# A change to a kernel

A Trainium2 kernel in raw Bass. Each change is traced through the code before it is run; then its result is given, and at the end why.

## The inputs

From the reference program:

~~~python
kernel_name = 'mk_adj_preln_d1_adj_r2_39692c'
_drawn_inputs = setup_inputs
def setup_inputs(seed: int=0):
    np.random.seed(seed)
    _w = jnp.asarray
    def _rec_inputs():
        import jax
        import jax.numpy as jnp
        _gk = jax.random.key(seed)
        x = -0.001547 + 1.001 * jax.random.normal(jax.random.fold_in(_gk, 1), (64, 128, 128), jnp.float32)
        _w = (1.0 + jnp.arange(128, dtype=jnp.float32)) ** (-0.5)
        _w = _w / _w.mean()
        _pij = jnp.clip(0.125 * _w[:, None] * _w[None, :], 0.0, 1.0)
        _a = jax.random.uniform(jax.random.fold_in(_gk, 2), (64, 128, 128)) < _pij
        _a = jnp.logical_or(_a, jnp.swapaxes(_a, -1, -2))
        _a = jnp.logical_or(_a, jnp.eye(128, dtype=bool))
        _af = _a.astype(jnp.float32)
        _af = _af * jax.random.uniform(jax.random.fold_in(_gk, 3), (64, 128, 128), jnp.float32, 0.05, 4.99997)
        adj = _af
        return (x, adj)
    x, adj = _rec_inputs()
    def _L0_gnn_setup():
        import jax, jax.numpy as jnp
        import numpy as np
        B, N, NAB, NF, NG = (8, 128, 128, 128, 64)
        CUTOFF = 5.0
        LN2 = float(np.log(2.0))
        def ssp(x):
            return jax.nn.softplus(x) - LN2
        key = jax.random.key(seed)
        ks = jax.random.split(key, 12)
        r = jax.random.normal(ks[0], (B, N, NAB), dtype=jnp.float32)
        e = jax.random.uniform(ks[1], (B, N, N), dtype=jnp.float32) * CUTOFF
        A = (jax.random.uniform(ks[2], (B, N, N)) < 0.3).astype(jnp.float32)
        s = 0.05
        W1 = jax.random.normal(ks[3], (NF, NG), dtype=jnp.float32) * s
        b1 = jnp.zeros((NF,), jnp.float32)
        W2 = jax.random.normal(ks[4], (NF, NF), dtype=jnp.float32) * s
        b2 = jnp.zeros((NF,), jnp.float32)
        Wa = jax.random.normal(ks[5], (NF, NAB), dtype=jnp.float32) * s
        Wd1 = jax.random.normal(ks[6], (NAB, NF), dtype=jnp.float32) * s
        bd1 = jnp.zeros((NAB,), jnp.float32)
        Wd2 = jax.random.normal(ks[7], (NAB, NAB), dtype=jnp.float32) * s
        bd2 = jnp.zeros((NAB,), jnp.float32)
        return {'r': r, 'e': e, 'A': A, 'W1': W1, 'b1': b1, 'W2': W2, 'b2': b2, 'Wa': Wa, 'Wd1': Wd1, 'bd1': bd1, 'Wd2': Wd2, 'bd2': bd2}
    _L0_gnn_all = _L0_gnn_setup()
    _L0_gnn_in = {k: v for k, v in _L0_gnn_all.items() if k in ('W1', 'b1', 'W2', 'b2', 'Wa', 'Wd1', 'bd1', 'Wd2', 'bd2')}
    del _L0_gnn_all
    return {'x': x, 'adj': adj, 'L0_gnn_W1': _L0_gnn_in['W1'], 'L0_gnn_b1': _L0_gnn_in['b1'], 'L0_gnn_W2': _L0_gnn_in['W2'], 'L0_gnn_b2': _L0_gnn_in['b2'], 'L0_gnn_Wa': _L0_gnn_in['Wa'], 'L0_gnn_Wd1': _L0_gnn_in['Wd1'], 'L0_gnn_bd1': _L0_gnn_in['bd1'], 'L0_gnn_Wd2': _L0_gnn_in['Wd2'], 'L0_gnn_bd2': _L0_gnn_in['bd2']}
def setup_inputs(seed=0):
    import zlib
    import numpy as np
    out = dict(_drawn_inputs(seed))
    spreads = {'L0_gnn_b1': (0.0, 0.1),
     'L0_gnn_b2': (0.0, 0.1),
     'L0_gnn_bd1': (0.0, 0.346),
     'L0_gnn_bd2': (0.0, 0.1)}
    factors = {}
    for name, (base, spread) in spreads.items():
        noise = np.random.default_rng([zlib.crc32(name.encode()), seed]).standard_normal(out[name].shape)
        drawn = base * np.exp(spread * noise) if base else spread * noise
        out[name] = jnp.asarray(drawn.astype(out[name].dtype))
    for name, factor in factors.items():
        out[name] = (out[name] * factor).astype(out[name].dtype)
    return out
~~~

## The kernel

This version passes the check below.

~~~python
import numpy as np
import concourse.bass as bass
from concourse import mybir
from contextlib import ExitStack
B, N, F, M = 64, 128, 128, 64
P = 128
ROWS_PER_TILE = 8
TILES = N // ROWS_PER_TILE
GROUPS = 4
ROWS = N // GROUPS
HALF = GROUPS * N
QUARTERS = 4
QT = TILES // QUARTERS
CUTOFF = 5.0
OFFSETS = np.arange(M, dtype=np.float32) * np.float32(CUTOFF / (M - 1))
WIDTH = OFFSETS[1] - OFFSETS[0]
COEFF = float(np.float32(-0.5) / (WIDTH * WIDTH))
LN2 = 0.6931471805599453
EXP_CEILING = 2.0 ** 60
SAFE_Z = 40.0
EPS = 1e-5
SLOT_Y, SLOT_HIDDEN, SLOT_X, SLOT_RF, SLOT_OUT = 2, 4, 10, 12, 14
SLOTS = [SLOT_Y, SLOT_HIDDEN, SLOT_X, SLOT_RF, SLOT_OUT]
STEP_STATS, STEP_NORM = 5, 7
STEP_EXP, STEP_CEILING, STEP_LN, STEP_SOFTPLUS = 5, 7, 9, 11
STEP_B2 = 3
FIRST_SLOTS = 2
def gnn_kernel(nc, x_t, adj_t, dist_rows, w1, w1_t, w2_t, wa_t, wd1_t, wd2_t, b1, b2, bd1, bd2,
               neg_offsets, selectors, identity, out_t):
    fp32 = mybir.dt.float32
    bf16 = mybir.dt.bfloat16
    fp32r = mybir.dt.float32r
    ALU = mybir.AluOpType
    ACT = mybir.ActivationFunctionType
    AX = mybir.AxisListType.X
    ctx = ExitStack()
    with ctx:
        def sb(name, shape, dt=fp32):
            return ctx.enter_context(nc.sbuf_tensor(name, shape, dt))
        def ps(name, shape):
            return ctx.enter_context(nc.psum_tensor(name, shape, fp32))
        def sem(name):
            return ctx.enter_context(nc.semaphore(name))
        w1_nat = sb("w1_nat", [P, M])
        w1_abs = sb("w1_abs", [P, M])
        w1_sb = sb("w1_sb", [P, F])
        w1_high = sb("w1_high", [P, F], fp32r)
        w1_low = sb("w1_low", [P, F], fp32r)
        w2_sb = sb("w2_sb", [P, F])
        wa_sb = sb("wa_sb", [P, F])
        wd1_sb = sb("wd1_sb", [P, F])
        wd2_sb = sb("wd2_sb", [P, F])
        b1_col = sb("b1_col", [P, 1])
        b1_shift = sb("b1_shift", [P, 1])
        bd1_col = sb("bd1_col", [P, 1])
        b2_all = sb("b2_all", [P, F])
        bd2_all = sb("bd2_all", [P, F])
        offs_col = sb("offs_col", [P, 1])
        half_col = sb("half_col", [P, 1])
        power_col = sb("power_col", [P, 1])
        sel_sb = sb("sel_sb", [3 * ROWS, TILES, P], bf16)
        ident = sb("ident", [P, P])
        z_bound = sb("z_bound", [P, 2])
        z_most = sb("z_most", [1, 1])
        z_safe = sb("z_safe", [1, 1], mybir.dt.int32)
        x_sb = sb("x_sb", [P, 2, F])
        adj_sb = sb("adj_sb", [P, 2, N])
        dist_in = sb("dist_in", [ROWS, 2, HALF])
        dist_rest = sb("dist_rest", [ROWS, HALF])
        dist_mid = sb("dist_mid", [ROWS, HALF], bf16)
        dist3 = sb("dist3", [3 * ROWS, 2, HALF], bf16)
        diag = sb("diag", [P, N, ROWS])
        stats = sb("stats", [P, 6])
        mean_var = sb("mean_var", [P, 2])
        var_eps = sb("var_eps", [P, 1])
        rstd = sb("rstd", [P, 1])
        xn = sb("xn", [P, F])
        xnt = sb("xnt", [P, N])
        rf = sb("rf", [P, 2, F])
        rf_b2 = sb("rf_b2", [P, F])
        x_bd2 = sb("x_bd2", [P, 4, F])
        y_sb = sb("y_sb", [P, F])
        yt = sb("yt", [P, N])
        zd = sb("zd", [P, N])
        soft_d = sb("soft_d", [P, N])
        hd = sb("hd", [P, N])
        out_sb = sb("out_sb", [P, F])
        sq = sb("sq", [P, 2, HALF])
        gauss = sb("gauss", [P, 2, HALF])
        parts = sb("parts", [P, 2, 2, HALF], fp32r)
        soft = sb("soft", [P, 2, 2 * HALF])
        h = sb("h", [P, 2, 2 * HALF])
        msg = sb("msg", [P, 4, 2, HALF])
        z_ps = ps("z_ps", [P, 2, 2 * HALF])
        dist_ps = ps("dist_ps", [P, HALF])
        filt_ps = ps("filt_ps", [P, 2, HALF])
        y_ps = ps("y_ps", [P, HALF])
        slot_ps = dist_ps[:, 0:P]
        first_ps = filt_ps[:, 0, 0:P]
        bound_ps = filt_ps[0:1, 1, 0:P]
        weights_in = sem("weights_in")
        batch_in = sem("batch_in")
        cleared = sem("cleared")
        own_step = sem("own_step")
        bound_ready = sem("bound_ready")
        bound_row = sem("bound_row")
        flag_set = sem("flag_set")
        diag_zeroed = sem("diag_zeroed")
        diag_set = sem("diag_set")
        dist_split = sem("dist_split")
        dist_ready = sem("dist_ready")
        sq_done = sem("sq_done")
        gauss_done = sem("gauss_done")
        high_done = sem("high_done")
        parts_done = sem("parts_done")
        z_ready = sem("z_ready")
        exp_done = sem("exp_done")
        clamp_done = sem("clamp_done")
        ln_done = sem("ln_done")
        h_done = sem("h_done")
        filt_ready = sem("filt_ready")
        msg_done = sem("msg_done")
        summed = sem("summed")
        y_done = sem("y_done")
        slot_ready = sem("slot_ready")
        slot_done = sem("slot_done")
        mean_done = sem("mean_done")
        var_ready = sem("var_ready")
        rstd_done = sem("rstd_done")
        xn_done = sem("xn_done")
        rf_b2_done = sem("rf_b2_done")
        soft_d_exp = sem("soft_d_exp")
        soft_d_cut = sem("soft_d_cut")
        soft_d_ln = sem("soft_d_ln")
        hd_done = sem("hd_done")
        out_written = sem("out_written")
        FILT_CREDIT, MSG_CREDIT, Y_CREDIT, OUT_CREDIT = 2, 8, 1, 32
        def slot_count(b, slot):
            return FIRST_SLOTS + len(SLOTS) * b + SLOTS.index(slot) + 1
        block = ctx.enter_context(nc.Block())
        LOADS = 16 * 3
        @block.sync
        def _(sp):
            def load(b, buf):
                sp.dma_start(dist_in[:, buf, :], dist_rows[:, b, :]).then_inc(batch_in, 16)
                sp.dma_start(x_sb[:, buf, :], x_t[:, b, :]).then_inc(batch_in, 16)
                sp.dma_start(adj_sb[:, buf, :], adj_t[:, b, :]).then_inc(batch_in, 16)
            def store(b, count):
                sp.wait_ge(slot_done, count)
                sp.dma_start(out_t[:, b, :], out_sb[:, :]).then_inc(out_written, 16)
            sp.sem_inc(out_written, OUT_CREDIT)
            load(0, 0)
            for dst, src in ((offs_col, neg_offsets), (w1_nat, w1), (w1_sb[0:M, :], w1_t), (w1_sb[M:2 * M, :], w1_t),
                             (b1_col, b1), (ident, identity), (sel_sb, selectors), (wa_sb, wa_t), (w2_sb, w2_t),
                             (b2_all, b2.partition_broadcast(P)), (bd2_all, bd2.partition_broadcast(P)),
                             (wd1_sb, wd1_t), (wd2_sb, wd2_t), (bd1_col, bd1)):
                sp.dma_start(dst[:], src).then_inc(weights_in, 16)
            sp.wait_ge(batch_in, LOADS)
            load(1, 1)
            sp.wait_ge(dist_split, 2)
            load(2, 0)
            with sp.Fori(1, B - 2) as b:
                sp.wait_ge(dist_split, b + 2)
                load(b + 2, b % 2)
                store(b - 1, slot_count(b, SLOT_OUT))
            for b in range(B - 2, B + 1):
                store(b - 1, slot_count(b, SLOT_OUT) if b < B else slot_count(B, SLOT_HIDDEN) + 1)
            sp.wait_ge(out_written, OUT_CREDIT + 16 * B)
        WEIGHTS = 16 * 14
        @block.gpsimd
        def _(pool):
            def split(b, buf):
                src = dist_in[:, buf, :]
                nc.gpsimd.tensor_copy(dist3[0:ROWS, buf, :], src)
                pool.drain()
                nc.gpsimd.tensor_tensor(dist_rest[:, :], src, dist3[0:ROWS, buf, :], ALU.subtract)
                pool.drain()
                nc.gpsimd.tensor_copy(dist_mid[:, :], dist_rest[:, :])
                pool.drain()
                nc.gpsimd.tensor_copy(dist3[ROWS:2 * ROWS, buf, :], dist_mid[:, :])
                nc.gpsimd.tensor_tensor(dist3[2 * ROWS:3 * ROWS, buf, :], dist_rest[:, :], dist_mid[:, :],
                                        ALU.subtract)
                pool.drain().then_inc(dist_split, 1)
            def set_diag(b, q):
                r = ROWS // QUARTERS
                blocks = diag[:, :, :].rearrange("p (c r) s -> p c (r s)", c=GROUPS)
                first = q * r * (ROWS + 1)
                to = blocks[:, :, first:first + (r - 1) * (ROWS + 1) + 1:ROWS + 1]
                a = adj_sb[:, b % 2, :].rearrange("p (c r) -> p c r", c=GROUPS)[:, :, q * r:(q + 1) * r]
                nc.gpsimd.tensor_tensor(to, a, a, ALU.mult).then_inc(diag_set, 1)
            def norm_help(b):
                nc.gpsimd.tensor_tensor(x_bd2[:, b % 4, :], x_sb[:, b % 2, :], bd2_all[:, :], ALU.add)
                pool.wait_ge(var_ready, b + 1)
                nc.gpsimd.tensor_tensor(rstd[:, :], var_eps[:, :], power_col[:, :], ALU.pow).then_inc(rstd_done, 1)
            def rf_by_b2(b, count):
                pool.wait_ge(slot_done, count)
                nc.gpsimd.tensor_tensor(rf_b2[:, :], rf[:, b % 2, :], b2_all[:, :], ALU.mult).then_inc(rf_b2_done, 1)
            pool.wait_ge(batch_in, LOADS)
            split(0, 0)
            nc.gpsimd.memset(diag[:, :, :], 0.0).then_inc(diag_zeroed, 1)
            pool.wait_ge(weights_in, WEIGHTS)
            pool.wait_ge(cleared, 4)
            norm_help(0)
            pool.wait_ge(diag_zeroed, 1)
            for q in range(QUARTERS):
                set_diag(0, q)
            rf_by_b2(0, FIRST_SLOTS)
            with pool.Fori(0, B) as b:
                with pool.If(b < B - 1):
                    pool.wait_ge(batch_in, LOADS * (b + 2))
                    split(b + 1, (b + 1) % 2)
                with pool.Else():
                    pool.sem_inc(dist_split, 1)
                for q in range(QUARTERS):
                    if q == 1:
                        norm_help(b + 1)
                    if q == 3:
                        rf_by_b2(b + 1, slot_count(b, SLOT_RF))
                    pool.wait_ge(summed, MSG_CREDIT + 2 * TILES * b + 2 * QT * (q + 1))
                    set_diag(b + 1, q)
        @block.vector
        def _(dve):
            dve.sem_inc(msg_done, FILT_CREDIT)
            dve.sem_inc(y_done, Y_CREDIT)
            nc.vector.memset(y_sb[:, :], 0.0).then_inc(cleared, 1)
            nc.vector.memset(x_bd2[:, 3, :], 0.0).then_inc(cleared, 1)
            nc.vector.memset(power_col[:, :], -0.5).then_inc(cleared, 1)
            nc.vector.memset(half_col[:, :], 0.5).then_inc(cleared, 1)
            def norm_stats(b):
                nc.vector.bn_stats(stats[:, :], x_sb[:, b % 2, :])
                dve.drain()
                nc.vector.bn_aggr(mean_var[:, :], stats[:, :]).then_inc(mean_done, 1)
                dve.wait_ge(mean_done, b + 1)
                nc.vector.tensor_scalar(var_eps[:, :], mean_var[:, 1:2], EPS, None, ALU.add).then_inc(var_ready, 1)
            def normalise(b):
                dve.wait_ge(rstd_done, b + 1)
                nc.vector.tensor_scalar(xn[:, :], x_sb[:, b % 2, :], mean_var[:, 0:1], rstd[:, 0:1],
                                        ALU.subtract, ALU.mult).then_inc(xn_done, 1)
            def take_x(src, count):
                dve.wait_ge(slot_ready, count)
                nc.vector.tensor_scalar(xnt[:, :], src, 0.0, None, ALU.max).then_inc(slot_done, 1)
            def take_rf(b, src, count):
                dve.wait_ge(slot_ready, count)
                nc.vector.tensor_copy(rf[:, b % 2, :], src).then_inc(slot_done, 1)
            def take_y(count):
                dve.wait_ge(slot_ready, count)
                nc.vector.tensor_copy(yt[:, :], slot_ps).then_inc(slot_done, 1)
            def take_hidden(count):
                dve.wait_ge(slot_ready, count)
                nc.vector.tensor_scalar(zd[:, :], slot_ps, bd1_col[:, 0:1], None, ALU.add).then_inc(slot_done, 1)
            def cut_hidden(turn):
                dve.wait_ge(soft_d_exp, turn)
                nc.vector.tensor_scalar(soft_d[:, :], soft_d[:, :], EXP_CEILING, None, ALU.min).then_inc(soft_d_cut, 1)
            def softplus_hidden(turn):
                dve.wait_ge(soft_d_ln, turn)
                nc.vector.scalar_tensor_tensor(out=hd[:, :], in0=zd[:, :], scalar=-LN2, in1=soft_d[:, :],
                                               op0=ALU.add, op1=ALU.max).then_inc(hd_done, 1)
            def take_out(b, count, written):
                dve.wait_ge(slot_ready, count)
                dve.wait_ge(out_written, written)
                nc.vector.tensor_tensor(out_sb[:, :], slot_ps, x_bd2[:, b % 4, :], ALU.add).then_inc(slot_done, 1)
            def slot(b, n):
                if n == SLOT_Y:
                    take_y(slot_count(b, n))
                if n == SLOT_HIDDEN:
                    take_hidden(slot_count(b, n))
                if n == SLOT_X:
                    take_x(slot_ps, slot_count(b, n))
                if n == SLOT_RF:
                    take_rf(b + 1, slot_ps, slot_count(b, n))
                if n == SLOT_OUT:
                    take_out(b + 3, slot_count(b, n), 16 * b + 16)
            def between(b, n):
                if n == STEP_STATS:
                    dve.wait_ge(dist_split, b + 2)
                    norm_stats(b + 1)
                if n == STEP_NORM:
                    normalise(b + 1)
                if n == STEP_CEILING:
                    cut_hidden(b + 1)
                if n == STEP_SOFTPLUS:
                    softplus_hidden(b + 1)
            def clamp(tile, buf):
                dve.wait_ge(exp_done, tile + 1)
                nc.vector.tensor_scalar(soft[:, buf, :], soft[:, buf, :], EXP_CEILING, None, ALU.min).then_inc(clamp_done, 1)
            def split_high(tile, buf):
                dve.wait_ge(gauss_done, tile + 1)
                for u in range(2):
                    own_half = slice(u * M, (u + 1) * M)
                    nc.vector.tensor_copy(parts[own_half, buf, u, :], gauss[own_half, buf, :]).then_inc(high_done, 1)
            def split_low(tile, buf):
                for u in range(2):
                    own_half, other = slice(u * M, (u + 1) * M), slice((1 - u) * M, (2 - u) * M)
                    dve.wait_ge(high_done, 2 * tile + u + 1)
                    last = nc.vector.tensor_tensor(parts[other, buf, u, :], gauss[own_half, buf, :],
                                                   parts[own_half, buf, u, :].bitcast(fp32), ALU.subtract)
                last.then_inc(parts_done, 1)
            def messages(t, b, n):
                buf = n % 4
                slot(b, n)
                for u in range(2):
                    if u == 1:
                        split_high(t + 3, (n + 1) % 2)
                    dve.wait_ge(filt_ready, 2 * t + u + 1)
                    dve.wait_ge(summed, 2 * t + u + 1)
                    nc.vector.tensor_tensor(msg[:, buf, u, :].rearrange("p (c f) -> p c f", c=GROUPS),
                                            filt_ps[:, u, :].rearrange("p (c f) -> p c f", c=GROUPS),
                                            rf[:, b % 2, None, :].broadcast_to([P, GROUPS, F]),
                                            ALU.mult).then_inc(msg_done, 1)
            def take_sum(b):
                dve.wait_ge(summed, MSG_CREDIT + 2 * TILES * (b + 1))
                nc.vector.tensor_copy(y_sb[:, :], y_ps[:, 0:F]).then_inc(y_done, 1)
            steps = [0]
            def own(instruction):
                steps[0] += 1
                instruction.then_inc(own_step, 1)
                dve.wait_ge(own_step, steps[0])
            dve.wait_ge(batch_in, LOADS)
            norm_stats(0)
            dve.wait_ge(weights_in, WEIGHTS)
            own(nc.vector.tensor_copy(w1_high[:, :], w1_sb[:, :]))
            own(nc.vector.tensor_tensor(w1_low[:, :], w1_sb[:, :], w1_high[:, :].bitcast(fp32), ALU.subtract))
            own(nc.vector.scalar_tensor_tensor(out=w1_abs[:, :], in0=w1_nat[:, :], scalar=-1.0, in1=w1_nat[:, :],
                                               op0=ALU.mult, op1=ALU.max))
            own(nc.vector.scalar_tensor_tensor(out=z_bound[:, 1:2], in0=b1_col[:, :], scalar=-1.0, in1=b1_col[:, :],
                                               op0=ALU.mult, op1=ALU.max))
            own(nc.vector.tensor_reduce(z_bound[:, 0:1], w1_abs[:, :], AX, ALU.add))
            nc.vector.tensor_tensor(z_bound[:, 0:1], z_bound[:, 0:1], z_bound[:, 1:2], ALU.add).then_inc(bound_ready, 1)
            own(nc.vector.tensor_scalar(b1_shift[:, :], b1_col[:, :], -LN2, None, ALU.add))
            dve.wait_ge(bound_row, 1)
            own(nc.vector.tensor_reduce(z_most[:, :], bound_ps, AX, ALU.max))
            nc.vector.tensor_scalar(z_safe[:, :], z_most[:, :], SAFE_Z, None, ALU.is_le).then_inc(flag_set, 1)
            split_high(0, 0)
            split_low(0, 0)
            split_high(1, 1)
            split_low(1, 1)
            normalise(0)
            take_x(first_ps, 1)
            take_rf(0, first_ps, 2)
            dve.wait_ge(z_ready, 1)
            split_high(2, 0)
            split_low(2, 0)
            dve.wait_ge(flag_set, 1)
            safe = dve.value_load(z_safe[0:1, 0:1], min_val=0, max_val=1)
            with dve.If(safe > 0):
                with dve.Fori(0, B) as b:
                    for n in range(TILES):
                        t = b * TILES + n
                        messages(t, b, n)
                        split_low(t + 3, (n + 1) % 2)
                        between(b, n)
                    take_sum(b)
            with dve.Else():
                clamp(0, 0)
                with dve.Fori(0, B) as b:
                    for n in range(TILES):
                        t = b * TILES + n
                        buf = n % 2
                        dve.wait_ge(ln_done, t + 1)
                        nc.vector.scalar_tensor_tensor(out=h[:, buf, :], in0=z_ps[:, buf, :], scalar=b1_shift[:, 0:1],
                                                       in1=soft[:, buf, :], op0=ALU.add, op1=ALU.max).then_inc(h_done, 1)
                        clamp(t + 1, 1 - buf)
                        messages(t, b, n)
                        split_low(t + 3, 1 - buf)
                        between(b, n)
                    take_sum(b)
            take_y(slot_count(B, SLOT_Y))
            take_hidden(slot_count(B, SLOT_HIDDEN))
            cut_hidden(B + 1)
            softplus_hidden(B + 1)
            take_out(B - 1, slot_count(B, SLOT_HIDDEN) + 1, 16 * B + 16)
        @block.scalar
        def _(act):
            def square(tile, buf):
                act.wait_ge(dist_ready, tile + 1)
                nc.scalar.activation(sq[:, buf, :], dist_ps[:, :], ACT.Square, bias=offs_col[:, 0:1]).then_inc(sq_done, 1)
            def gaussians(tile, buf):
                act.wait_ge(sq_done, tile + 1)
                nc.scalar.activation(gauss[:, buf, :], sq[:, buf, :], ACT.Exp, scale=COEFF).then_inc(gauss_done, 1)
            def exp_z(tile, buf):
                act.wait_ge(z_ready, tile + 1)
                nc.scalar.activation(soft[:, buf, :], z_ps[:, buf, :], ACT.Exp, bias=b1_col[:, 0:1]).then_inc(exp_done, 1)
            def exp_hidden(count):
                act.wait_ge(slot_done, count)
                nc.scalar.activation(soft_d[:, :], zd[:, :], ACT.Exp).then_inc(soft_d_exp, 1)
            def ln_hidden(turn):
                act.wait_ge(soft_d_cut, turn)
                nc.scalar.activation(soft_d[:, :], soft_d[:, :], ACT.Ln, bias=half_col[:, 0:1],
                                     scale=0.5).then_inc(soft_d_ln, 1)
            def between(b, n):
                if n == STEP_EXP:
                    exp_hidden(slot_count(b, SLOT_HIDDEN))
                if n == STEP_LN:
                    ln_hidden(b + 1)
            nc.scalar.preload_act_table_set("natural_log_exp_and_others")
            act.wait_ge(cleared, 4)
            act.wait_ge(weights_in, WEIGHTS)
            square(0, 0)
            gaussians(0, 0)
            square(1, 1)
            gaussians(1, 1)
            act.wait_ge(parts_done, 1)
            square(2, 0)
            gaussians(2, 0)
            act.wait_ge(flag_set, 1)
            safe = act.value_load(z_safe[0:1, 0:1], min_val=0, max_val=1)
            exp_z(0, 0)
            with act.If(safe > 0):
                with act.Fori(0, B) as b:
                    for n in range(TILES):
                        t = b * TILES + n
                        buf = n % 2
                        act.wait_ge(exp_done, t + 1)
                        nc.scalar.activation(h[:, buf, :], soft[:, buf, :], ACT.Ln, bias=half_col[:, 0:1],
                                             scale=0.5).then_inc(h_done, 1)
                        square(t + 3, 1 - buf)
                        exp_z(t + 1, 1 - buf)
                        gaussians(t + 3, 1 - buf)
                        between(b, n)
            with act.Else():
                with act.Fori(0, B) as b:
                    for n in range(TILES):
                        t = b * TILES + n
                        buf = n % 2
                        act.wait_ge(clamp_done, t + 1)
                        nc.scalar.activation(soft[:, buf, :], soft[:, buf, :], ACT.Ln, bias=half_col[:, 0:1],
                                             scale=0.5).then_inc(ln_done, 1)
                        square(t + 3, 1 - buf)
                        exp_z(t + 1, 1 - buf)
                        gaussians(t + 3, 1 - buf)
                        between(b, n)
            exp_hidden(slot_count(B, SLOT_HIDDEN))
            ln_hidden(B + 1)
        @block.tensor
        def _(pe):
            def broadcast(tile, n, parity):
                nc.tensor.matmul(dist_ps[:, :], sel_sb[:, n, :], dist3[:, parity, :], start=True, stop=True).then_inc(dist_ready, 1)
            def filter1(tile, buf):
                pe.wait_ge(parts_done, tile + 1)
                for w, first in ((w1_high, True), (w1_low, False)):
                    for u in range(2):
                        last = nc.tensor.matmul(z_ps[:, buf, u * HALF:(u + 1) * HALF], w[:, :], parts[:, buf, u, :],
                                                start=first, stop=not first)
                last.then_inc(z_ready, 1)
            def filter2(t, b, n, buf):
                pe.wait_ge(h_done, t + 1)
                for u in range(2):
                    if u == 1:
                        if n in SLOTS:
                            pe.wait_ge(slot_done, slot_count(b, n))
                        else:
                            pe.wait_ge(sq_done, t + 4)
                        if n + 4 == TILES:
                            pe.wait_ge(dist_split, b + 2)
                        broadcast(t + 4, (n + 4) % TILES, (b + (n + 4) // TILES) % 2)
                    pe.wait_ge(msg_done, 2 * t + u + 1)
                    for c in range(GROUPS):
                        k = u * HALF + c * N
                        last = nc.tensor.matmul(filt_ps[:, u, c * F:(c + 1) * F], h[:, buf, k:k + N], w2_sb[:, :],
                                                start=True, stop=True)
                    last.then_inc(filt_ready, 1)
            def add_up(t, n):
                for u in range(2):
                    pe.wait_ge(msg_done, FILT_CREDIT + 2 * t + u + 1)
                    for c in range(GROUPS):
                        last = nc.tensor.matmul(y_ps[c * ROWS:(c + 1) * ROWS, 0:F], diag[:, c * ROWS + 2 * n + u, :],
                                                msg[:, n % 4, u, c * F:(c + 1) * F],
                                                start=n == 0 and u == 0, stop=n == TILES - 1 and u == 1)
                    last.then_inc(summed, 1)
            def add_b2(b):
                pe.wait_ge(rf_b2_done, b + 1)
                pe.wait_ge(diag_set, QUARTERS * (b + 1))
                blocks = diag[:, :, :].rearrange("p (c r) s -> p c (r s)", c=GROUPS)
                for c in range(GROUPS):
                    nc.tensor.matmul(y_ps[c * ROWS:(c + 1) * ROWS, 0:F], blocks[:, c, 0:ROWS * ROWS:ROWS + 1],
                                     rf_b2[:, :], start=False, stop=False)
            def transpose_y():
                nc.tensor.transpose(slot_ps, y_sb[:, :], ident[:, :]).then_inc(slot_ready, 1)
            def hidden(count):
                pe.wait_ge(slot_done, count)
                nc.tensor.matmul(slot_ps, wd1_sb[:, :], yt[:, :], start=True, stop=True).then_inc(slot_ready, 1)
            def transpose_x(b, to):
                pe.wait_ge(xn_done, b + 1)
                nc.tensor.transpose(to, xn[:, :], ident[:, :]).then_inc(slot_ready, 1)
            def project(to, count):
                pe.wait_ge(slot_done, count)
                nc.tensor.matmul(to, xnt[:, :], wa_sb[:, :], start=True, stop=True).then_inc(slot_ready, 1)
            def output(turn):
                pe.wait_ge(hd_done, turn)
                nc.tensor.matmul(slot_ps, hd[:, :], wd2_sb[:, :], start=True, stop=True).then_inc(slot_ready, 1)
            def slot(b, n):
                if n == SLOT_Y:
                    pe.wait_ge(y_done, Y_CREDIT + b)
                    transpose_y()
                if n == SLOT_HIDDEN:
                    hidden(slot_count(b, SLOT_Y))
                if n == SLOT_X:
                    transpose_x(b + 1, slot_ps)
                if n == SLOT_RF:
                    project(slot_ps, slot_count(b, SLOT_X))
                if n == SLOT_OUT:
                    output(b + 1)
            pe.sem_inc(summed, MSG_CREDIT)
            pe.wait_ge(cleared, 4)
            pe.wait_ge(weights_in, WEIGHTS)
            pe.wait_ge(dist_split, 1)
            broadcast(0, 0, 0)
            pe.wait_ge(bound_ready, 1)
            nc.tensor.matmul(bound_ps, z_bound[:, 0:1], ident[:, :], start=True, stop=True).then_inc(bound_row, 1)
            for tile in (1, 2):
                pe.wait_ge(sq_done, tile)
                broadcast(tile, tile, 0)
            transpose_x(0, first_ps)
            project(first_ps, 1)
            filter1(0, 0)
            filter1(1, 1)
            pe.wait_ge(sq_done, 3)
            broadcast(3, 3, 0)
            pe.wait_ge(slot_done, FIRST_SLOTS)
            pe.wait_ge(flag_set, 1)
            with pe.Fori(0, B) as b:
                for n in range(TILES):
                    t = b * TILES + n
                    buf = n % 2
                    if n in SLOTS:
                        pe.wait_ge(sq_done, t + 4)
                        slot(b, n)
                    filter2(t, b, n, buf)
                    filter1(t + 2, buf)
                    if n == 1:
                        pe.wait_ge(y_done, Y_CREDIT + b)
                    if n % QT == 1:
                        pe.wait_ge(diag_set, QUARTERS * b + n // QT + 1)
                    if n == STEP_B2:
                        add_b2(b)
                    if n % 2 == 1:
                        add_up(t - 1, n - 1)
                        add_up(t, n)
            pe.wait_ge(y_done, Y_CREDIT + B)
            transpose_y()
            hidden(slot_count(B, SLOT_Y))
            pe.wait_ge(slot_done, slot_count(B, SLOT_HIDDEN))
            output(B + 1)
def kernel(x, adj, L0_gnn_W1, L0_gnn_b1, L0_gnn_W2, L0_gnn_b2, L0_gnn_Wa, L0_gnn_Wd1, L0_gnn_bd1, L0_gnn_Wd2, L0_gnn_bd2):
    import ml_dtypes
    import concourse.bacc as bacc
    from concourse.bass_utils import run_bass_kernel_spmd
    rows = adj.reshape(B, GROUPS, ROWS, N).transpose(2, 0, 1, 3).reshape(ROWS, B, HALF)
    sel = np.zeros((3, ROWS, TILES, 2, M), np.float32)
    for r in range(ROWS):
        sel[:, r, r // 2, r % 2, :] = 1.0
    arrays = {
        "x_t": x.transpose(1, 0, 2), "adj_t": adj.transpose(2, 0, 1), "dist_rows": rows,
        "w1": L0_gnn_W1, "w1_t": L0_gnn_W1.T, "w2_t": L0_gnn_W2.T, "wa_t": L0_gnn_Wa.T,
        "wd1_t": L0_gnn_Wd1.T, "wd2_t": L0_gnn_Wd2.T,
        "b1": L0_gnn_b1.reshape(P, 1), "b2": L0_gnn_b2, "bd1": L0_gnn_bd1.reshape(P, 1), "bd2": L0_gnn_bd2,
        "neg_offsets": np.tile(-OFFSETS, 2).reshape(P, 1),
        "selectors": sel.reshape(3 * ROWS, TILES, P).astype(ml_dtypes.bfloat16),
        "identity": np.eye(P, dtype=np.float32),
    }
    arrays = {k: np.ascontiguousarray(v) for k, v in arrays.items()}
    nc = bacc.Bacc("TRN2", target_bir_lowering=False, num_devices=1)
    args = [nc.dram_tensor(k, v.shape, mybir.dt.from_np(v.dtype), kind="ExternalInput").ap() for k, v in arrays.items()]
    out_t = nc.dram_tensor("out_t", (P, B, F), mybir.dt.float32, kind="ExternalOutput").ap()
    gnn_kernel(nc, *args, out_t)
    got = run_bass_kernel_spmd(nc, [arrays], core_ids=[0]).results[0]["out_t"]
    return np.ascontiguousarray(got.transpose(1, 0, 2))
~~~

## The check

Each version is built for the chip and then run in the instruction-level simulator with its race detector on. The run must end, and the outputs must be finite and agree with the reference within bounds. A version can fail by a data race, a semaphore race, a deadlock, NaN or inf, wrong values, a read of memory that it has not written, or a refusal by the build. The simulator fills memory that was never written with NaN and refuses most reads of bytes that still belong to an earlier tile.

## Change 1, to the kernel above

~~~diff
--- before.py
+++ after.py
@@ -11,6 +11,7 @@
 HALF = GROUPS * N
 QUARTERS = 4
 QT = TILES // QUARTERS
+SUM_TILES = 4
 CUTOFF = 5.0
 OFFSETS = np.arange(M, dtype=np.float32) * np.float32(CUTOFF / (M - 1))
 WIDTH = OFFSETS[1] - OFFSETS[0]
@@ -23,7 +24,6 @@
 SLOTS = [SLOT_Y, SLOT_HIDDEN, SLOT_X, SLOT_RF, SLOT_OUT]
 STEP_STATS, STEP_NORM = 5, 7
 STEP_EXP, STEP_CEILING, STEP_LN, STEP_SOFTPLUS = 5, 7, 9, 11
-STEP_B2 = 3
 FIRST_SLOTS = 2
 def gnn_kernel(nc, x_t, adj_t, dist_rows, w1, w1_t, w2_t, wa_t, wd1_t, wd2_t, b1, b2, bd1, bd2,
                neg_offsets, selectors, identity, out_t):
@@ -90,7 +90,7 @@
         parts = sb("parts", [P, 2, 2, HALF], fp32r)
         soft = sb("soft", [P, 2, 2 * HALF])
         h = sb("h", [P, 2, 2 * HALF])
-        msg = sb("msg", [P, 4, 2, HALF])
+        msg = sb("msg", [P, 2 * SUM_TILES, 2, HALF])
         z_ps = ps("z_ps", [P, 2, 2 * HALF])
         dist_ps = ps("dist_ps", [P, HALF])
         filt_ps = ps("filt_ps", [P, 2, HALF])
@@ -134,7 +134,7 @@
         soft_d_ln = sem("soft_d_ln")
         hd_done = sem("hd_done")
         out_written = sem("out_written")
-        FILT_CREDIT, MSG_CREDIT, Y_CREDIT, OUT_CREDIT = 2, 8, 1, 32
+        FILT_CREDIT, MSG_CREDIT, Y_CREDIT, OUT_CREDIT = 2, 4 * SUM_TILES, 1, 32
         def slot_count(b, slot):
             return FIRST_SLOTS + len(SLOTS) * b + SLOTS.index(slot) + 1
         block = ctx.enter_context(nc.Block())
@@ -296,7 +296,7 @@
                                                    parts[own_half, buf, u, :].bitcast(fp32), ALU.subtract)
                 last.then_inc(parts_done, 1)
             def messages(t, b, n):
-                buf = n % 4
+                buf = n % (2 * SUM_TILES)
                 slot(b, n)
                 for u in range(2):
                     if u == 1:
@@ -464,7 +464,7 @@
                     pe.wait_ge(msg_done, FILT_CREDIT + 2 * t + u + 1)
                     for c in range(GROUPS):
                         last = nc.tensor.matmul(y_ps[c * ROWS:(c + 1) * ROWS, 0:F], diag[:, c * ROWS + 2 * n + u, :],
-                                                msg[:, n % 4, u, c * F:(c + 1) * F],
+                                                msg[:, n % (2 * SUM_TILES), u, c * F:(c + 1) * F],
                                                 start=n == 0 and u == 0, stop=n == TILES - 1 and u == 1)
                     last.then_inc(summed, 1)
             def add_b2(b):
@@ -527,15 +527,14 @@
                         slot(b, n)
                     filter2(t, b, n, buf)
                     filter1(t + 2, buf)
-                    if n == 1:
+                    if n == SUM_TILES - 1:
                         pe.wait_ge(y_done, Y_CREDIT + b)
-                    if n % QT == 1:
+                    if n % SUM_TILES == SUM_TILES - 1:
                         pe.wait_ge(diag_set, QUARTERS * b + n // QT + 1)
-                    if n == STEP_B2:
-                        add_b2(b)
-                    if n % 2 == 1:
-                        add_up(t - 1, n - 1)
-                        add_up(t, n)
+                        for k in range(SUM_TILES):
+                            add_up(t - SUM_TILES + 1 + k, n - SUM_TILES + 1 + k)
+                            if n - SUM_TILES + 1 + k == 0:
+                                add_b2(b)
             pe.wait_ge(y_done, Y_CREDIT + B)
             transpose_y()
             hidden(slot_count(B, SLOT_Y))
~~~

### Trace

1. The diff in order.
   - `SUM_TILES = 4` is new and `STEP_B2` goes.
   - `msg` grows from 4 to 8 tile slots.
   - `MSG_CREDIT` goes from 8 to 16.
   - The vector engine's `buf` in `messages` and the `msg` index in `add_up` become `n % 8`.
   - In the PE loop, the `y_done` wait moves from n=1 to n=3. The `diag_set` wait moves from n=1,5,9,13 to n=3,7,11,15.
   - `add_up` runs in groups of four tiles instead of two. `add_b2` follows tile 0's sums instead of preceding tile 2's.

2. Space. `msg` is now 8*2*512*4 = 32768 B per partition, up from 16384. The other large buffers are `diag` 16384, `parts`, `soft` and `h` 8192 each, and `sq`, `gauss`, `sel_sb` and `dist_in` 4096 each. The rest come to roughly 20 KiB, so the total is near 110 KiB against about 208 KiB usable. PSUM is unchanged: 4+1+2+1 = 8 banks. Names: `STEP_B2` has no remaining use, and `SUM_TILES` is module level.

3. Slot reuse in `msg`. Can tile t be written while tile t-8 is still being read? The writer waits `summed >= 2*t + u + 1`, and 16 of that is credit, so the real count is 2(t-8)+u+1. That is exactly the increment after `add_up(t-8)` half u. At t=8, u=0 it needs 17, which tile 0's first sum gives. At t=16 (b=1, n=0) the slot is 0, last used by t=8, and the wait asks for 33 = 16+17, tile 8's first half. TILES=16 divides by 8, so slots stay aligned across batches. The producer and consumer indices agree.

4. Deadlock around the credit. At PE n=3 the group needs messages 0..3, and `messages(3)` asks `summed >= 8`, already below the credit. At n=7 it needs messages 4..7, and tile 7 half 1 asks 16, equal to the credit. At n=11, tile 11 half 1 asks 24 = 16+8, supplied by the n=3 group. At n=15 it asks 32 = 16+16, supplied by the n=7 group. The vector engine is therefore never held by the group that waits for it.

5. Other inputs of `messages(t)` while PE sits in the group. `filt_ready` 2t+2 comes from `filter2(t)`, already issued. `split_high(t + 3)` needs `gauss_done` t+4. That needs `broadcast(t+3)`, issued in `filter2` of t-1, and in the scalar queue `exp_z(t+1)`, whose `z_ready` t+2 comes from `filter1(t+1)` of trip t-1. All lie before the group. The old code also called `add_up(t, n)` at odd n, with this same requirement.

6. `diag` waits. The n=3 group reads rows 2n+u for n=0..3, rows 0..7, which is quarter 0. `set_diag` quarter q writes rows 8q..8q+7. The wait at n=3 is 4b+1, at n=7 4b+2, at n=11 4b+3, at n=15 4b+4. Each group stays within one quarter, since QT is also 4.

7. Overwriting `diag`. The pool waits `MSG_CREDIT + 32b + 8(q+1)`, and the credit rises with the constant, so real 32b+8 means tiles 0..3 are summed. `add_b2` reads all quarters' diagonals. Could quarter 0 of b+1 land before that read? `add_b2(b)` is issued after tile 0 and before tile 1, and the eighth increment of the batch comes from tile 3. The Trainium skill's TensorE page says matmuls start and complete in program order, so the pool's wait covers `add_b2`.

8. Can `add_b2(b)` get its inputs? It wants `diag_set >= 4(b+1)`. The last of those is `set_diag(b, 3)` in pool trip b-1, released by the n=15 group of batch b-1. It wants `rf_b2_done >= b+1`, from `rf_by_b2(b, ...)` in the same trip, which needs only `summed` real 24 of batch b-1 (the n=11 group) and the n=12 slot. For b=0 the prologue gives both. Nothing in batch b after n=3 is required. `rf_b2` is rewritten only after real 32b+24, later than `add_b2(b)`.

9. PSUM accumulation. Per quadrant c, `start` is true only at n=0, u=0; then tile 0's u=1 runs, then `add_b2` with `start=False`, then tiles 1..3. The Trainium skill's PSUM page says such a write adds where the bit is set. Tile 0 sets columns 0:F in each of the four quadrants, and each c occupies one whole quadrant. Condition `n - SUM_TILES + 1 + k == 0` holds only for n=3, k=0, so `add_b2` runs once per batch. The last group ends with `stop` at n=15.

10. `y_ps` before the first sum. Does the moved wait still precede the write? At n=3, `pe.wait_ge(y_done, Y_CREDIT + b)` stands before the group, and `take_sum(b-1)` gives b+1. No `y_ps` write remains at n=1. `SLOT_Y` at n=2 has its own wait. `take_sum(b)` waits 16+32(b+1), reached after n=15. It overwrites `y_sb` after that, and `transpose_y` was issued earlier on PE than those sums.

11. The larger credit lets the vector engine run four tiles looser against `add_up`. Did some other buffer rely on the old bound?
   - `parts` for t+3 overwrites tile t+1's, read by `filter1(t+1)`. `filt_ready` 2t+1 is waited first, and `filter2(t)` follows that read on PE.
   - `filt_ps` is covered by PE's `msg_done` waits.
   - `gauss` overwrite follows `z_ready` t+2, itself after `parts_done` t+2.
   - `h[buf]` for t follows `z_ready` t+1 from `filter1(t)`, issued after `filter2(t-2)`.
   - `rf[(b+1)%2]` at n=12 follows `summed` real 32b+8 or more, past the `rf_by_b2(b-1)` and `add_b2(b-1)` chain.
   None needs the old credit.

12. The pool's timing. `norm_help(b+1)` runs after real 32b+8, i.e. after n=3, then waits `var_ready` from n=5. The vector engine's `normalise` after n=7's messages waits `rstd_done`. The pool's release came at n=3, so no cycle forms. `split(b+1)` writes `dist3` of batch b-1's parity only after that batch's final sums, by which time its last broadcast (issued at n=11) is done. `x_bd2[(b+1)%4]` was last read in batch b-2.

13. Weighing. Space, slots, credits, diagonal quarters, accumulation flags and waits all close. The riskiest access is the vector write of `msg[:, n % 8]` over tile t-8, closed by `dve.wait_ge(summed, 2 * t + u + 1)` with a credit of 16. Next is `add_b2` against the pool's quarter 0, closed by the eighth `summed` increment. The summation order of the b2 term moves only slightly in fp32. The forecast is a pass.

Verdict before the run: it passes the check (chance of passing: 95 in 100).

### Result

The version passed the check.

## Why change 1 passed

A near version failed with a data race:

~~~text
RaceCondition: Single-core race (core 0)
READ(diag) without proper synchronization with prior op WRITE(diag) which is Pool instruction #24, but this READ is only synchronized with Pool instructions through #23.
Prior Instruction I-214 :  PL TensorTensor out=[dt.float32@diag_set:[[4096, 128], [1024, 4], [33, 8]]] in=[dt.float32@adj_sb_set:R[Pool_tmp_223][[256, 128], [32, 4], [1, 8]], dt.float32@adj_sb_set:R[Pool_tmp_223][[256, 128], [32, 4], [1, 8]]] op=AluOpType.mult  update:S[diag_set]++1
[cut]
~~~

From that version to this one:

~~~diff
--- before.py
+++ after.py
@@ -25,5 +25,4 @@
 STEP_STATS, STEP_NORM = 5, 7
 STEP_EXP, STEP_CEILING, STEP_LN, STEP_SOFTPLUS = 5, 7, 9, 11
-STEP_B2 = 7
 FIRST_SLOTS = 2
 def gnn_kernel(nc, x_t, adj_t, dist_rows, w1, w1_t, w2_t, wa_t, wd1_t, wd2_t, b1, b2, bd1, bd2,
@@ -533,8 +532,8 @@
                     if n % SUM_TILES == SUM_TILES - 1:
                         pe.wait_ge(diag_set, QUARTERS * b + n // QT + 1)
-                        if n == STEP_B2:
-                            add_b2(b)
                         for k in range(SUM_TILES):
                             add_up(t - SUM_TILES + 1 + k, n - SUM_TILES + 1 + k)
+                            if n - SUM_TILES + 1 + k == 0:
+                                add_b2(b)
             pe.wait_ge(y_done, Y_CREDIT + B)
             transpose_y()
~~~

The fragile place is `add_b2`. It reads the diagonals of all four quarters of `diag`, and its only `diag` wait is `diag_set >= QUARTERS * (b + 1)`. The pool may write quarter 0 of batch b+1 once `summed` reaches `MSG_CREDIT + 32b + 8`, where the eighth real increment comes from tile 3, half 1.

In this version `if n - SUM_TILES + 1 + k == 0` issues `add_b2` after tile 0 and before tiles 1 to 3. The increment that frees quarter 0 is therefore queued behind the read. The TensorE page says matmuls start and complete in program order, so the read is finished by then.

The near version had `STEP_B2 = 7` and called `add_b2(b)` at n=7. By then the n=3 group had already released `set_diag(b + 1, 0)`, whose increment is 4b+5, while `add_b2` waits only for 4b+4. The message reports a `diag` read not synchronized with a Pool `TensorTensor` write of pattern `[33, 8]` that updates `diag_set`. That is a `set_diag`, likely quarter 0 of the next batch; the cut message does not name the reader, which is likely the `add_b2` matmul. The rule that a read needs an ordering against that write comes from the message. The original kernel was protected by `STEP_B2 = 3`, ahead of the sums of tiles 2 and 3.

The trace in hindsight. The forecast was right. Step 7 decided it: it asked whether quarter 0 of batch b+1 could land before `add_b2` reads it, and closed this with the eighth increment of tile 3. Step 8 showed that the inputs of `add_b2` arrive without anything from batch b after n=3. The pass agrees with the deadlock, slot and accumulation checks of steps 3, 4 and 9 in the simulator; a chip run is not run.

To carry over. When a read of a whole buffer is moved among grouped sums that release the buffer in parts, check that it is issued before the increment which lets the other engine overwrite the first part. A wait for the buffer being filled does not hold off the next batch's overwrite.
